# A change to a kernel

A Trainium2 kernel in Tile for eight cores. Each change is traced through the code before it is run; then its result is given, and at the end why.

## The inputs

From the reference program:

~~~python
kernel_name = 'mk_flamingo_gated_d1_seqx_r4_fb8cf6'
~~~

The reference program's inputs, by name, type and shape, before any split over the cores:

~~~text
x: bfloat16 [16, 256, 512]
ctx_2048: bfloat16 [16, 256, 512]
g_xattn: bfloat16 [1]
g_ffn: bfloat16 [1]
L0_xattn_ssm_kernel: bfloat16 [32, 512]
L0_xattn_D: bfloat16 [32]
L0_ffn_conv_w: bfloat16 [512, 2]
L0_ffn_Wq: bfloat16 [512, 256]
L0_ffn_Wk: bfloat16 [512, 256]
L0_ffn_Wv: bfloat16 [512, 512]
L0_ffn_Wg: bfloat16 [512, 512]
L0_ffn_router_w: bfloat16 [16, 32, 2]
L0_ffn_Wout: bfloat16 [512, 512]
~~~

## The kernel

This version passes the check below.

~~~python
import ml_dtypes
import numpy as np
import concourse.bass as bass
import concourse.tile as tile
from concourse import mybir
F32 = mybir.dt.float32
I32 = mybir.dt.int32
BF16 = mybir.dt.bfloat16
F16 = mybir.dt.float16
ACT = mybir.ActivationFunctionType
ALU = mybir.AluOpType
AX = mybir.AxisListType
P = 128
L = 512
NH = 4
NB = 16
EPS = 1e-5
ORDER = (1, 2, 3, 0)
DORDER = (1, 2, 3, 0, 4)
class Buf:
    def __init__(self, tag=None, cap=0, make=None, fifo=False):
        self.tag, self.cap, self.make, self.fifo = tag, cap, make, fifo
        self.tile = None
        self.users = []
    def __getitem__(self, k):
        return self.tile[k]
class Op:
    __slots__ = ("eng", "dur", "fn", "deps", "outs", "bufs", "n", "rank", "ready", "end", "left", "lat", "head")
class Plan:
    def __init__(self):
        self.ops, self.wr, self.rd = [], {}, {}
    def op(self, eng, dur, fn, r=(), w=(), touch=(), after=(), lat=0, head=0):
        o = Op()
        o.eng, o.dur, o.fn, o.n, o.lat, o.head = eng, dur, fn, len(self.ops), lat, head
        deps = set(after)
        for k in r:
            if k in self.wr:
                deps.add(self.wr[k])
        for k in w:
            if k in self.wr:
                deps.add(self.wr[k])
            deps.update(self.rd.get(k, ()))
        for k in r:
            self.rd.setdefault(k, []).append(o)
        for k in w:
            self.wr[k] = o
            self.rd[k] = []
        o.deps = deps
        o.bufs = {k[0] if isinstance(k, tuple) else k for k in (*r, *w, *touch)}
        o.bufs = {b for b in o.bufs if isinstance(b, Buf) and b.tag}
        for b in o.bufs:
            b.users.append(o)
        self.ops.append(o)
        return o
    def run(self, bias, look):
        ops = self.ops
        for o in ops:
            o.outs, o.left, o.ready = [], len(o.deps), 0
        for o in ops:
            for d in o.deps:
                d.outs.append(o)
        def gap(a, b):
            return a.lat + (GAP_SAME.get(a.eng, 0) if a.eng == b.eng else GAP)
        for o in reversed(ops):
            o.rank = o.dur + max([gap(o, q) + q.rank for q in o.outs], default=o.lat)
        prio = {o: o.rank - bias * o.head for o in ops}
        free, slots, alive, left = {}, {}, {}, {}
        for o in ops:
            for b in o.bufs:
                slots.setdefault(b.tag, [0] * b.cap)
                left[b] = len(b.users)
        order_of = {}
        for o in ops:
            for b in sorted(o.bufs, key=id):
                if b.fifo and b not in order_of.setdefault(b.tag, []):
                    order_of[b.tag].append(b)
        ready = {o for o in ops if not o.left}
        out = []
        while ready:
            best = {}
            for o in ready:
                t = max(free.get(o.eng, 0), o.ready)
                ok = True
                for b in o.bufs:
                    if b not in alive:
                        fr = slots[b.tag]
                        if not fr or (b.fifo and order_of[b.tag][0] is not b):
                            ok = False
                            break
                        t = max(t, min(fr) + GAP)
                if ok:
                    best.setdefault(o.eng, []).append((t, o))
            assert best, "no operation can be placed: " + str(len(ready))
            pick = None
            for eng, c in best.items():
                t0 = min(t for t, _ in c)
                t, o = max((e for e in c if e[0] <= t0 + look), key=lambda e: (prio[e[1]], -e[1].n))
                if pick is None or t < pick[0]:
                    pick = (t, o)
            t, o = pick
            ready.remove(o)
            for b in o.bufs:
                if b not in alive:
                    fr = slots[b.tag]
                    fr.remove(min(fr))
                    if b.fifo:
                        order_of[b.tag].pop(0)
                    alive[b] = 0
                left[b] -= 1
                alive[b] = max(alive[b], t + o.dur)
                if not left[b]:
                    slots[b.tag].append(alive[b])
            o.end = t + o.dur
            free[o.eng] = o.end
            out.append(o)
            for q in o.outs:
                q.left -= 1
                q.ready = max(q.ready, o.end + gap(o, q))
                if not q.left:
                    ready.add(q)
        assert len(out) == len(ops)
        return out
PE, AC, DV, PL, DM, IN = "pe", "act", "dve", "pool", "dma", "in"
GAP = 180
GAP_SAME = {DV: 130, AC: 180, PL: 150, PE: 0}
BIAS = 9000
LOOK = 100
POOL_Z2 = (1, 2)
POOL_M1 = (0, 1)
def input_shard_spec():
    core = ("core_a", "core_b", "hbm")
    return {
        "x": (None, core, None),
        "ctx_2048": (None, core, None),
        "L0_xattn_ssm_kernel": (core, None),
        "L0_xattn_D": (core,),
    }
def _consts():
    p = np.arange(P)
    b = p % NB
    j = p // NB
    eye = np.eye(P, dtype=np.float32)
    same = j[:, None] == j[None, :]
    mask = (same & (b[:, None] <= b[None, :])).astype(np.float32)
    mask64 = np.concatenate([mask[:64, :64], mask[64:, 64:]], 0)
    tri = (p[::-1, None] <= p[None, :]).astype(np.float32)
    blk = p[:, None] // 32 == p[None, :] // 32
    cen = eye - blk.astype(np.float32) / 32.0
    sel = (p[:, None] // 32 == np.arange(4)[None, :]).astype(np.float32)
    inv = 1.0 / 10000.0 ** (np.arange(0, 16, 2, dtype=np.float32) / 16.0)
    ang = b[:, None].astype(np.float32) * inv[None, :]
    cos, sin = np.cos(ang), np.sin(ang)
    cc = np.concatenate([cos, cos], 1)
    ss = np.concatenate([-sin, sin], 1)
    lp1 = (b[:, None] + 1).astype(np.float32)
    return np.concatenate([eye, eye, tri, mask, cen, cc, ss, sel, -sel, lp1, eye[::-1], mask64], 1).astype(np.float16)
C_TRI, C_MASK, C_CEN, C_CC, C_SS, C_SEL, C_LP, C_FLIP, C_M64 = 256, 384, 512, 640, 656, 672, 680, 681, 809
def kernel(tc, ins, outs):
    nc = tc.nc
    x, ctx = ins["x"], ins["ctx_2048"]
    out = outs[0]
    cst = _consts()
    NC_ = cst.shape[1]
    ctab = nc.inline_tensor(cst)
    itab = nc.inline_tensor(np.eye(P, dtype=np.float32).astype(ml_dtypes.bfloat16))
    kpad = nc.dram_tensor("kpad", [1, 2 * P], BF16)
    with tc.tile_pool(name="const", bufs=1) as cp, \
            tc.tile_pool(name="work", bufs=2) as wp, \
            tc.tile_pool(name="small", bufs=3) as sp, \
            tc.tile_pool(name="psx", bufs=1, space=bass.MemoryType.PSUM) as px:
        def bank(tag, cap, dt=F32, n=512, fifo=False):
            return Buf("ps_" + tag, cap, lambda: px.tile([P, n], dt, tag=tag, bufs=cap, name=tag), fifo)
        def work(name, shape, dt=F16, cap=2, fifo=False):
            return Buf(name, cap, lambda: wp.tile([P] + shape, dt, tag=name, bufs=cap, name=name), fifo)
        ctx_sb = cp.tile([P, NH, L], BF16, name="ctx_sb")
        x_sb = cp.tile([P, NH, L], BF16, name="x_sb")
        zer = cp.tile([1, P], BF16, name="zer")
        cb = cp.tile([P, NC_], F16, name="cb")
        toep = cp.tile([P, NH, L], F16, name="toep")
        toepr = cp.tile([P, NH, L], BF16, name="toepr")
        dvec = cp.tile([P, NH], BF16, name="dvec")
        gv = cp.tile([P, 2], BF16, name="gv")
        wqk = cp.tile([P, 4, 512], BF16, name="wqk")
        wv = cp.tile([P, 4, 512], BF16, name="wv")
        wg = cp.tile([P, 4, 512], BF16, name="wg")
        wo = cp.tile([P, 4, 512], BF16, name="wo")
        cw = cp.tile([P, 4, 2], BF16, name="cw")
        rwc = cp.tile([P, 4, 2], BF16, name="rwc")
        ka = ins["L0_xattn_ssm_kernel"][:, :]
        kp = kpad[:, :]
        def row_view(t, h, n=1):
            return t[:, 8 * h:8 * h + 8, :].rearrange("b j l -> j b l")
        def load_w(eng, dst, name):
            eng.dma_start(out=dst, in_=ins[name][:, :].rearrange("(t p) n -> p t n", p=P))
        def load_toep(eng, h):
            if h:
                src = bass.AP(ka.tensor, ka.offset + h * L - (P - 1), [[1, P], [1, L]])
                eng.dma_start(out=toepr[:, h, :], in_=src)
            else:
                eng.dma_start(out=toepr[:, h, P:], in_=bass.AP(ka.tensor, ka.offset + 1, [[1, P], [1, L - P]]))
                eng.dma_start(out=toepr[:, h, 0:P], in_=bass.AP(kp.tensor, kp.offset + 1, [[1, P], [1, P]]))
        h0 = ORDER[0]
        identb = cp.tile([P, P], BF16, name="identb")
        nc.scalar.dma_start(out=ctx_sb[:, h0, :], in_=row_view(ctx, h0))
        nc.sync.dma_start(out=identb[:], in_=itab[:, :])
        load_toep(nc.sync, h0)
        nc.scalar.dma_start(out=x_sb[:, h0, :], in_=row_view(x, h0))
        nc.sync.dma_start(out=cb[:], in_=ctab[:, :])
        nc.gpsimd.dma_start(out=dvec[:], in_=ins["L0_xattn_D"][:].partition_broadcast(P))
        nc.gpsimd.dma_start(out=gv[:, 0:1], in_=ins["g_xattn"][:].partition_broadcast(P))
        nc.gpsimd.dma_start(out=gv[:, 1:2], in_=ins["g_ffn"][:].partition_broadcast(P))
        nc.gpsimd.memset(zer[:], 0.0)
        nc.gpsimd.dma_start(out=kp[:, 0:P], in_=zer[:])
        nc.gpsimd.dma_start(out=kp[:, P:2 * P], in_=ka[0:1, 0:P])
        load_w(nc.sync, wv[:], "L0_ffn_Wv")
        h = ORDER[1]
        nc.sync.dma_start(out=ctx_sb[:, h, :], in_=row_view(ctx, h))
        nc.sync.dma_start(out=x_sb[:, h, :], in_=row_view(x, h))
        load_toep(nc.sync, h)
        nc.sync.dma_start(out=rwc[:], in_=ins["L0_ffn_router_w"][:, :, :].rearrange("(t a) d r -> (a d) t r", a=4))
        nc.sync.dma_start(out=cw[:], in_=ins["L0_ffn_conv_w"][:, :].rearrange("(t p) k -> p t k", p=P))
        load_w(nc.sync, wqk[:, :, 0:256], "L0_ffn_Wq")
        load_w(nc.sync, wqk[:, :, 256:512], "L0_ffn_Wk")
        load_w(nc.sync, wg[:], "L0_ffn_Wg")
        for h in ORDER[2:]:
            nc.sync.dma_start(out=ctx_sb[:, h, :], in_=row_view(ctx, h))
            nc.sync.dma_start(out=x_sb[:, h, :], in_=row_view(x, h))
            load_toep(nc.sync, h)
        load_w(nc.sync, wo[:], "L0_ffn_Wout")
        ieye = cb[:, 0:256]
        ident = cb[:, 0:128]
        tri = cb[:, C_TRI:C_TRI + P]
        flip = cb[:, C_FLIP:C_FLIP + P]
        maskb = cb[:, C_MASK:C_MASK + P]
        mask64 = cb[:, C_M64:C_M64 + 64]
        ccb = cb[:, C_CC:C_CC + 16]
        ssb = cb[:, C_SS:C_SS + 16]
        lp1 = cp.tile([P, 1], F32, name="lp1")
        dvf = cp.tile([P, NH], F32, name="dvf")
        tg = cp.tile([P, 2], F32, name="tg")
        mhalf = cp.tile([P, 1], F32, name="mhalf")
        qn = cp.tile([P, 4, NH, L], F16, name="qn")
        cwf = cp.tile([P, 4, 2], F32, name="cwf")
        dg = cp.tile([P, 2, 4, P], F16, name="dg")
        w2 = cp.tile([P, 2, 4, 16], F16, name="w2")
        wvc = cp.tile([P, 4, 512], F16, name="wvc")
        cenb = cp.tile([P, P], BF16, name="cenb")
        rsel = cp.tile([P, 4, 2, 4], BF16, name="rsel")
        wvT = cp.tile([P, 4, 512], BF16, name="wvT")
        xtp = [cp.tile([P, 4, 8, 17], F16, name="xtp%d" % c) for c in range(NH)]
        every = {c: [cp.tile([P, 8, w], BF16, name="every%d_%d" % (c, i)) for i in range(512 // w)]
                 for c in ORDER for w in (256 if c == ORDER[-1] else 512,)}
        plan = Plan()
        V, S, G, T = nc.vector, nc.scalar, nc.gpsimd, nc.tensor
        head = [0]
        def op(eng, dur, fn, r=(), w=(), touch=(), after=(), lat=0):
            def emit(o):
                for b in o.bufs:
                    if b.tile is None:
                        b.tile = b.make()
                fn()
            return plan.op(eng, dur, emit, r, w, touch, after, lat, head[0])
        def arrives(ns, *keys):
            plan.op("in%d" % len(plan.ops), ns, lambda o: None, (), keys)
        for i, (h, tc_, tx, tt) in enumerate(zip(ORDER, (2900, 6700, 11600, 12700), (4000, 7200, 12000, 13200), (3400, 7500, 12400, 13700))):
            arrives(tc_, ("ctx", h))
            arrives(tx, ("x", h))
            arrives(tt, ("toepr", h))
        arrives(2300, "identb")
        arrives(4700, "cb")
        arrives(3900, "dvec")
        arrives(6300, "gv")
        arrives(6200, "wv")
        arrives(7800, "rwc")
        arrives(8000, "cw")
        arrives(9600, "wqk")
        arrives(11200, "wg")
        arrives(15200, "wo")
        op(DV, 70, lambda: V.tensor_copy(dvf[:], dvec[:]), ["dvec"], ["dvf"])
        op(AC, 95, lambda: S.activation(tg[:], gv[:], ACT.Tanh), ["gv"], ["tg"])
        op(PL, 41, lambda: G.memset(mhalf[:], -0.5), [], ["mhalf"])
        op(PL, 124, lambda: G.tensor_copy(lp1[:], cb[:, C_LP:C_LP + 1]), ["cb"], ["lp1"])
        def newton(v, n, y):
            a = work("nwa%d" % n, [n], F32, 3)
            op(DV, 80, lambda: V.tensor_scalar(y[:].bitcast(I32), v[:].bitcast(I32), -0.5, 0x5F3759DF, ALU.mult, ALU.add), [v], [y])
            for _ in range(3):
                op(DV, 80, lambda: V.tensor_tensor(a[:], y[:], y[:], ALU.mult), [y], [a])
                op(DV, 80, lambda: V.scalar_tensor_tensor(a[:], a[:], -0.5, v[:], ALU.mult, ALU.mult), [a, v], [a])
                op(DV, 80, lambda: V.scalar_tensor_tensor(y[:], a[:], 1.5, y[:], ALU.add, ALU.mult), [a, y], [y])
        def ln(src, srckey, i, touch=()):
            s6, mv, v, y = work("s6", [6], F32, 3), work("mv", [2], F32, 4), work("v1", [1], F32, 3), work("r1", [1], F32, 4)
            op(DV, 600, lambda: V.bn_stats(s6[:], src()), [srckey], [s6])
            op(DV, 75, lambda: V.bn_aggr(mv[:], s6[:]), [s6], [mv])
            op(DV, 70, lambda: V.tensor_scalar(v[:], mv[:, 1:2], EPS, None, ALU.add), [mv], [v])
            if i in (0, NH - 1):
                newton(v, 1, y)
            else:
                op(PL, 505, lambda: G.tensor_tensor(y[:], v[:], mhalf[:], ALU.pow), [v, "mhalf"], [y])
            return mv, y
        def toeplitz(i, h):
            t0 = work("t0", [P], F16, 2)
            op(DV, 135, lambda: V.tensor_tensor(t0[:], toepr[:, h, 0:P], tri, ALU.mult), [("toepr", h), "cb"], [t0])
            op(DV, 263, lambda: V.scalar_tensor_tensor(toep[:, h, 0:P], flip, dvf[:, h:h + 1], t0[:], ALU.mult, ALU.add),
               [t0, "dvf", "cb"], [("toep", h, 0)])
            if i:
                op(PL, 443, lambda: G.tensor_copy(toep[:, h, P:L], toepr[:, h, P:L]), [("toepr", h)], [("toep", h, 1)])
            else:
                op(DV, 169, lambda: V.tensor_copy(toep[:, h, P:L], toepr[:, h, P:L]), [("toepr", h)], [("toep", h, 1)])
        def qprep(i, h):
            mv, y = ln(lambda: x_sb[:, h, :], ("x", h), i)
            rs = work("rs", [1], F32, 3)
            op(DV, 130, lambda: V.tensor_scalar(rs[:], y[:], tg[:, 0:1], None, ALU.mult), [y, "tg"], [rs])
            op(DV, 323, lambda: V.tensor_scalar(qn[:, 0, h, :], x_sb[:, h, :], mv[:, 0:1], rs[:], ALU.subtract, ALU.mult),
               [("x", h), mv, rs], [("q", h, 0)])
            for d in range(1, 4):
                if i == 0:
                    rp = bank("m", 4)
                    def f1(d=d, rp=rp):
                        T.matmul(rp[:], ieye[:, 16 * d:16 * d + P], qn[:, 0, h, :], start=True, stop=True)
                    def f2(d=d, rp=rp):
                        S.copy(qn[:, d, h, :], rp[:])
                    op(PE, 263, f1, [("q", h, 0), "cb"], [rp])
                    op(AC, 478, f2, [rp], [("q", h, d)])
                else:
                    def f3(d=d):
                        k = 16 * d
                        nc.sync.dma_start(out=qn[0:P - k, d, h, :], in_=qn[k:P, 0, h, :])
                        nc.sync.dma_start(out=qn[P - k:P, d, h, :], in_=qn[0:k, 0, h, :])
                    op(DM, 1100, f3, [("q", h, 0)], [("q", h, d)], lat=2000)
        xs = {}
        def xattn(i, h):
            cr = work("cr", [L], BF16, 3, True)
            ca = ctx_sb[:, h, :]
            back = bass.AP(ca.tensor, ca.offset + P - 1, [list(ca.ap[0]), [P, 4], [-1, P]])
            eng, o, dur = (G, PL, 550) if i else (V, DV, 202)
            op(o, dur, lambda: eng.tensor_copy(cr[:].rearrange("p (k c) -> p k c", k=4), back), [("ctx", h)], [cr])
            tp = bank("t", 1, BF16, 1024)
            def transp():
                tpv = tp[:, 0:768].rearrange("p (k c) -> p k c", k=4)
                for k in range(4):
                    src = cr[:, P * k:P * k + P]
                    T.transpose(tpv[:, k, 0:128], src, identb[:])
                    T.transpose(tpv[:, k, 128:192], src, identb[:, 0:64])
            op(PE, 400, transp, [cr, "identb"], [tp])
            cT = work("cT", [4, 192], F16, 2, True)
            op(AC, 691, lambda: S.copy(cT[:], tp[:, 0:768].rearrange("p (k c) -> p k c", k=4)), [tp], [cT])
            kv = work("kv", [5, 4, P], F16, 2, True)
            for d in DORDER:
                def f(d=d):
                    V.tensor_tensor(kv[:, d, :, :], cT[:, :, 0:P], cT[:, :, 16 * d:16 * d + P], ALU.mult)
                op(DV, 335, f, [cT], [(kv, d)])
            toeplitz(i, h)
            qprep(i, h)
            acc = bank("acc", 1, fifo=True)
            first = op(PE, 263, lambda: T.matmul(acc[:], identb[:], x_sb[:, h, :], start=True, stop=False),
                       [("x", h), "identb"], [(acc, 0)])
            adds = []
            def reduce(d, z, last=False):
                def f():
                    T.matmul(acc[:], ieye[:, P - 16 * d:2 * P - 16 * d] if d else ident, z[:], start=False, stop=last)
                adds.append(op(PE, 263, f, [z, "cb"], [(acc, 1)] if last else [], [acc], [first] + (adds if last else [])))
            z2s = {}
            for n, d in enumerate(DORDER):
                y = bank("y", 2, fifo=True)
                def conv(d=d, y=y):
                    for k in range(4):
                        T.matmul(y[:, P * k:L], kv[:, d, k, :], toep[:, h, 0:L - P * k], start=(k == 0), stop=(k == 3))
                op(PE, 670, conv, [(kv, d), ("toep", h, 0), ("toep", h, 1)], [y])
                ysb = work("ysb", [L], F16, 4, True)
                def evac(y=y, ysb=ysb):
                    S.copy(ysb[:], y[:])
                op(AC, 478, evac, [y], [ysb])
                z = work("z", [L], F16, 6, True)
                def gate(z=z, ysb=ysb):
                    V.tensor_tensor(z[:], ysb[:], qn[:, 0, h, :], ALU.mult)
                op(DV, 335, gate, [ysb, ("q", h, 0)], [z])
                if d:
                    reduce(d, z, n == 4)
                else:
                    z2s[0] = z
                if 1 <= d <= 3:
                    z2 = z2s[d] = work("z2", [L], F16, 6, True)
                    e, o, dur = (G, PL, 1107) if d in POOL_Z2 else (V, DV, 335)
                    def gate2(z2=z2, ysb=ysb, d=d, e=e):
                        e.tensor_tensor(z2[:], ysb[:], qn[:, d, h, :], ALU.mult)
                    op(o, dur, gate2, [ysb, ("q", h, d)], [z2])
                if d in (2, 0):
                    pair = (1, 2) if d == 2 else (3, 0)
                    a, b = z2s[pair[0]], z2s[pair[1]]
                    def add(a=a, b=b):
                        G.tensor_tensor(a[:], a[:], b[:], ALU.add)
                    op(PL, 1107, add, [a, b], [a])
                    reduce(0, a)
            x1 = work("x1", [L], F16, 4)
            mv, y = ln(lambda: acc[:], (acc, 1), i)
            nb = work("nb", [1], F32, 3)
            op(DV, 70, lambda: V.scalar_tensor_tensor(nb[:], mv[:, 0:1], -1.0, y[:], ALU.mult, ALU.mult), [mv, y], [nb])
            xn = work("xn", [L], F16, 2)
            op(AC, 664, lambda: S.activation(xn[:], acc[:], ACT.Identity, bias=nb[:], scale=y[:]), [(acc, 1), nb, y], [xn])
            op(AC, 478, lambda: S.copy(x1[:], acc[:]), [(acc, 1)], [x1])
            xs[h] = (x1, xn)
        def prep_conv():
            for c in range(NH):
                def f0(c=c):
                    G.memset(xtp[c][:, :, :, 0:1], 0.0)
                op(PL, 141, f0, [], [("xtp0", c)])
            op(PL, 130, lambda: G.tensor_copy(cwf[:], cw[:]), ["cw"], ["cwf"])
            for k in range(2):
                for t in range(4):
                    def f1(k=k, t=t):
                        G.tensor_scalar(dg[:, k, t, :], ident, cwf[:, t, k:k + 1], None, ALU.mult)
                    op(PL, 574, f1, ["cwf", "cb"], [("dg", k, t)])
        def prep_v():
            op(PL, 230, lambda: G.tensor_copy(cenb[:], cb[:, C_CEN:C_CEN + P]), ["cb"], ["cenb"])
            op(PL, 195, lambda: G.tensor_tensor(
                rsel[:], rwc[:].unsqueeze(3).to_broadcast([P, 4, 2, 4]),
                cb[:, C_SEL:C_SEL + 8].rearrange("p (r a) -> p r a", r=2).unsqueeze(1).to_broadcast([P, 4, 2, 4]), ALU.mult),
               ["rwc", "cb"], ["rsel"])
            for u in range(4):
                tp = bank("m", 4, BF16, 512)
                def f1(u=u, tp=tp):
                    for t in range(4):
                        T.transpose(tp[:, P * t:P * t + P], wv[:, t, P * u:P * u + P], identb[:])
                def f2(u=u, tp=tp):
                    S.copy(wvT[:, u, :], tp[:])
                op(PE, 270, f1, ["wv", "identb"], [tp])
                op(AC, 478, f2, [tp], [("wvT", u)])
            w2p = bank("m", 4)
            for t in range(4):
                cps = bank("m", 4)
                def f3(t=t, cps=cps):
                    for u in range(4):
                        lhs = wvT[:, u, P * t:P * t + P]
                        T.matmul(cps[:, P * u:P * u + P], lhs, cenb[:], start=True, stop=True)
                        for r in range(2):
                            T.matmul(w2p[:, 16 * t + 4 * u:16 * t + 4 * u + 4], lhs, rsel[:, u, r, :], start=(r == 0), stop=(r == 1))
                def f4(t=t, cps=cps):
                    S.copy(wvc[:, t, :], cps[:])
                op(PE, 450, f3, [("wvT", u) for u in range(4)] + ["cenb", "rsel"], [cps, (w2p, t)])
                op(AC, 478, f4, [cps], [("wvc", t)])
            w2v = lambda: w2p[:, 0:64].rearrange("p (t a) -> p t a", t=4)
            op(DV, 131, lambda: V.tensor_copy(w2[:, 0], w2v()), [(w2p, t) for t in range(4)], ["w2h"])
            op(DV, 135, lambda: V.tensor_tensor(w2[:, 1], w2v(), w2[:, 0], ALU.subtract), [(w2p, t) for t in range(4)] + ["w2h"], ["w2"])
        def ffn(i, c):
            last = i == NH - 1
            x1, xn = xs[c]
            xp = xtp[c]
            xt = bank("t", 1, F16, 1024)
            def tr():
                for t in range(4):
                    T.transpose(xt[:, P * t:P * t + P], xn[:, P * t:P * t + P], ident)
            op(PE, 270, tr, [xn, "cb"], [xt])
            op(AC, 478, lambda: S.copy(xp[:, :, :, 1:17], xt[:, 0:512].rearrange("p (t j b) -> p t j b", t=4, j=8)), [xt], [("xtp", c)])
            hps = bank("m", 4)
            def cv():
                for t in range(4):
                    sl = slice(P * t, P * t + P)
                    T.matmul(hps[:, sl], dg[:, 1, t, :], xp[:, t, :, 1:17], start=True, stop=False)
                    T.matmul(hps[:, sl], dg[:, 0, t, :], xp[:, t, :, 0:16], start=False, stop=True)
            op(PE, 540, cv, [("xtp", c), ("xtp0", c)] + [("dg", k, t) for k in range(2) for t in range(4)], [hps])
            hT = work("hT", [4, P], F16, 3)
            op(AC, 478, lambda: S.activation(hT[:].rearrange("p t n -> p (t n)"), hps[:], ACT.Silu), [hps], [hT])
            dps = bank("m", 4)
            def rt_():
                for t in range(4):
                    for e in range(2):
                        T.matmul(dps[:, 0:16], hT[:, t, :], w2[:, e, t, :], start=(t == 0 and e == 0), stop=(t == 3 and e == 1))
            op(PE, 200, rt_, [hT, "w2"], [dps])
            def proj(w, key):
                ps = bank("m", 4)
                def f():
                    for t in range(4):
                        T.matmul(ps[:], hT[:, t, :], w[:, t, :], start=(t == 0), stop=(t == 3))
                op(PE, 1060, f, [hT] + key, [ps])
                return ps
            qkps = proj(wqk, ["wqk"])
            sgn = work("sgn", [16], F16, 3)
            op(DV, 85, lambda: V.tensor_scalar(sgn[:], dps[:, 0:16], 0.0, 2.0, ALU.is_ge, ALU.mult), [dps], [sgn])
            op(DV, 85, lambda: V.tensor_scalar(sgn[:], sgn[:], -1.0, None, ALU.add), [sgn], [sgn])
            th = work("th", [16], F32, 3)
            op(AC, 64, lambda: S.activation(th[:], dps[:, 0:16], ACT.Tanh, scale=0.5), [dps], [th])
            op(PE, 30, lambda: T.matmul(dps[:, 32:48], maskb, sgn[:], start=True, stop=True), [sgn, "cb"], [(dps, 1)])
            nsc = work("nsc", [16], F32, 3)
            op(DV, 85, lambda: V.tensor_tensor(nsc[:], dps[:, 32:48], sgn[:], ALU.mult), [(dps, 1), sgn], [nsc])
            qk = work("qk", [512], F16, 2)
            op(AC, 264, lambda: S.activation(qk[:, 0:256], qkps[:, 0:256], ACT.Silu), [qkps], [(qk, 0)])
            op(AC, 264, lambda: S.copy(qk[:, 256:512], qkps[:, 256:512]), [qkps], [(qk, 1)])
            m1, mm2, qk2 = work("m1", [512], F16, 2), work("mm2", [512], F16, 2), work("qk2", [32, 2, 16], F16, 2)
            tq = bank("t", 1, F16, 1024)
            qkT = work("qkT", [2, 4, P], F16, 2)
            for e in range(2):
                def half(t, e=e):
                    return t[:, 256 * e:256 * e + 256].rearrange("p (h f) -> p h f", f=16)
                eng, o, dur = (V, DV, 202) if (last or e not in POOL_M1) else (G, PL, 560)
                q4 = lambda e=e: qk[:, 256 * e:256 * e + 256].rearrange("p (h s f) -> p h s f", s=2, f=8)
                m4 = lambda e=e: mm2[:, 256 * e:256 * e + 256].rearrange("p (h s f) -> p h s f", s=2, f=8)
                def f1(e=e, eng=eng, half=half):
                    eng.tensor_tensor(half(m1), half(qk), ccb.unsqueeze(1).to_broadcast([P, 16, 16]), ALU.mult)
                def f2(e=e, q4=q4, m4=m4):
                    V.tensor_tensor(m4()[:, :, 0, :], q4()[:, :, 1, :], ssb[:, 0:8].unsqueeze(1).to_broadcast([P, 16, 8]), ALU.mult)
                def f3(e=e, q4=q4, m4=m4):
                    V.tensor_tensor(m4()[:, :, 1, :], q4()[:, :, 0, :], ssb[:, 8:16].unsqueeze(1).to_broadcast([P, 16, 8]), ALU.mult)
                def f4(e=e, half=half):
                    V.tensor_tensor(qk2[:, 16 * e:16 * e + 16, 0, :], half(m1), half(mm2), ALU.add)
                def f5(e=e):
                    V.tensor_tensor(qk2[:, 16 * e:16 * e + 16, 1, :], qk2[:, 16 * e:16 * e + 16, 0, :],
                                    sgn[:].unsqueeze(2).to_broadcast([P, 16, 16]), ALU.mult)
                def f6(e=e):
                    qkf = qk2[:].rearrange("p h s f -> p (h s f)")
                    for g in range(4):
                        sl = slice(512 * e + P * g, 512 * e + P * g + P)
                        T.transpose(tq[:, sl], qkf[:, sl], ident)
                def f7(e=e):
                    S.copy(qkT[:, e, :, :].rearrange("p g n -> p (g n)"), tq[:, 512 * e:512 * e + 512])
                op(o, dur, f1, [(qk, e), "cb"], [(m1, e)])
                op(DV, 130, f2, [(qk, e), "cb"], [(mm2, e, 0)])
                op(DV, 130, f3, [(qk, e), "cb"], [(mm2, e, 1)])
                op(DV, 200, f4, [(m1, e), (mm2, e, 0), (mm2, e, 1)], [(qk2, e, 0)])
                op(DV, 335, f5, [(qk2, e, 0), sgn], [(qk2, e, 1)])
                op(PE, 270, f6, [(qk2, e, 0), (qk2, e, 1), "cb"], [(tq, e)])
                op(AC, 478, f7, [(tq, e)], [(qkT, e)])
            gps = proj(wg, ["wg"])
            gsb = work("gsb", [512], F16, 2)
            op(AC, 478, lambda: S.activation(gsb[:], gps[:], ACT.Silu), [gps], [gsb])
            vps = proj(wvc, [("wvc", t) for t in range(4)])
            vsb = work("vsb", [512], F16, 2)
            op(AC, 478, lambda: S.copy(vsb[:], vps[:]), [vps], [vsb])
            ta, ta2, tat, tb, tb2 = [work(n, [16], F32, 3) for n in ("ta", "ta2", "tat", "tb", "tb2")]
            op(PL, 176, lambda: G.tensor_tensor(ta[:], th[:], sgn[:], ALU.mult), [th, sgn], [ta])
            op(PL, 245, lambda: G.tensor_scalar(ta[:], ta[:], 1.0, None, ALU.add), [ta], [ta])
            op(PL, 176, lambda: G.tensor_tensor(ta2[:], ta[:], ta[:], ALU.mult), [ta], [ta2])
            op(PL, 245, lambda: G.tensor_scalar(tat[:], ta[:], tg[:, 1:2], None, ALU.mult), [ta, "tg"], [tat])
            op(PL, 245, lambda: G.tensor_scalar(tb[:], nsc[:], lp1[:], 8.0 * EPS ** 0.5, ALU.add, ALU.mult), [nsc, "lp1"], [tb])
            op(PL, 176, lambda: G.tensor_tensor(tb2[:], tb[:], tb[:], ALU.mult), [tb], [tb2])
            ss = work("ss", [4, 4, 64], BF16, 2)
            ops = bank("m", 4)
            for r in range(4):
                sb = bank("m", 4)
                def f1(r=r, sb=sb):
                    for g in range(4):
                        for a in range(2):
                            sl = slice(64 * a, 64 * a + 64)
                            T.matmul(sb[sl, 64 * g:64 * g + 64], qkT[32 * r:32 * r + 32, 1, g, sl],
                                     qkT[32 * r:32 * r + 32, 0, g, sl], start=True, stop=True)
                def f2(r=r, sb=sb):
                    V.tensor_tensor(ss[:, r, :, :], sb[:, 0:256].rearrange("p (g n) -> p g n", g=4),
                                    mask64.unsqueeze(1).to_broadcast([P, 4, 64]), ALU.mult)
                op(PE, 270, f1, [(qkT, 0), (qkT, 1)], [sb])
                op(DV, 335, f2, [sb, "cb"], [(ss, r)])
            for r in range(4):
                def f3(r=r):
                    for g in range(4):
                        hd = 4 * g + r
                        for a in range(2):
                            sl = slice(64 * a, 64 * a + 64)
                            T.matmul(ops[sl, 32 * hd:32 * hd + 32], ss[sl, r, g, :], vsb[sl, 32 * hd:32 * hd + 32], start=True, stop=True)
                op(PE, 200, f3, [(ss, r), vsb], [(ops, r)])
            allops = [(ops, r) for r in range(4)]
            sq, og = work("sq", [512], F32, 2), work("og", [512], F32, 2)
            op(AC, 478, lambda: S.activation(sq[:], ops[:], ACT.Square), allops, [sq])
            vr, ro = work("vr", [16], F32, 3), work("ro", [16], F32, 3)
            op(DV, 602, lambda: V.tensor_tensor(og[:], ops[:], gsb[:], ALU.mult), allops + [gsb], [og])
            op(DV, 602, lambda: V.tensor_reduce(vr[:], sq[:].rearrange("p (h d) -> p h d", d=32), AX.X, ALU.add), [sq], [vr])
            op(DV, 85, lambda: V.scalar_tensor_tensor(vr[:], vr[:], 1.0 / 32.0, ta2[:], ALU.mult, ALU.mult), [vr, ta2], [vr])
            op(DV, 85, lambda: V.tensor_tensor(vr[:], vr[:], tb2[:], ALU.add), [vr, tb2], [vr])
            newton(vr, 16, ro)
            op(DV, 85, lambda: V.tensor_tensor(ro[:], ro[:], tat[:], ALU.mult), [ro, tat], [ro])
            go, goT = work("go", [512], F16, 2), work("goT", [4, P], F16, 2)
            op(DV, 602, lambda: V.tensor_tensor(go[:].rearrange("p (h d) -> p h d", d=32), og[:].rearrange("p (h d) -> p h d", d=32),
                                                ro[:].unsqueeze(2).to_broadcast([P, 16, 32]), ALU.mult), [og, ro], [go])
            gt = bank("t", 1, F16, 1024)
            def trg():
                for t in range(4):
                    T.transpose(gt[:, P * t:P * t + P], go[:, P * t:P * t + P], ident)
            op(PE, 270, trg, [go, "cb"], [gt])
            op(AC, 478, lambda: S.copy(goT[:].rearrange("p t n -> p (t n)"), gt[:, 0:512]), [gt], [goT])
            fps = bank("m", 4)
            def fin():
                T.matmul(fps[:], ident, x1[:], start=True, stop=False)
                for t in range(4):
                    T.matmul(fps[:], goT[:, t, :], wo[:, t, :], start=False, stop=(t == 3))
            op(PE, 1320, fin, [goT, x1, "wo", "cb"], [fps])
            mine = work("mine", [512], BF16, 2)
            w = 256 if last else 512
            for k in range(512 // w):
                sl = slice(k * w, k * w + w)
                ev = every[c][k]
                def send(k=k, sl=sl, ev=ev):
                    recv = cc.sems[i + k]
                    inc = cc.remote_dma_broadcast_einops(ev[:], mine[:, sl], remote_sem=recv, repeat="R p f -> S p R f")
                    cc.wait_inc(recv, inc, acquire=[ev[:]])
                    for r in range(8):
                        nc.sync.dma_start(out=row_view(out, 4 * r + c)[:, :, sl], in_=ev[:, r, :])
                def cpy(sl=sl):
                    S.copy(mine[:, sl], fps[:, sl])
                op(AC, 478 if w == 512 else 264, cpy, [fps], [(mine, k)])
                op(PL, 250, send, [(mine, k)], [("out", c, k)], lat=9000)
        for i, h in enumerate(ORDER):
            head[0] = i
            xattn(i, h)
            if i == 0:
                prep_conv()
                prep_v()
            ffn(i, h)
        with tc.collective(replica_groups=[list(range(8))], shared_outs=[e[:] for c in ORDER for e in every[c]], sems=NH + 1) as cc:
            ET = mybir.EngineType
            with tc.manual_schedule(engines={ET.PE, ET.Activation, ET.DVE, ET.Pool}):
                for o in plan.run(BIAS, LOOK):
                    o.fn(o)
~~~

## The check

Each version is built for the chip and then run in the instruction-level simulator with its race detector on. The run must end, and the outputs must be finite and agree with the reference within bounds. A version can fail by a data race, a semaphore race, a deadlock, NaN or inf, wrong values, a read of memory that it has not written, or a refusal by the build. The simulator fills memory that was never written with NaN and refuses most reads of bytes that still belong to an earlier tile. Tile gives a tile its slot at its first write; tiles of one tag take their slots in the order in which the code first writes them, while other ready work may be reordered; a deadlock over slots is found when the kernel is built.

## Change 1, to the kernel above

~~~diff
--- before.py
+++ after.py
@@ -589,8 +589,8 @@
                     recv = cc.sems[i + k]
                     inc = cc.remote_dma_broadcast_einops(ev[:], mine[:, sl], remote_sem=recv, repeat="R p f -> S p R f")
                     cc.wait_inc(recv, inc, acquire=[ev[:]])
-                    for r in range(8):
-                        nc.sync.dma_start(out=row_view(out, 4 * r + c)[:, :, sl], in_=ev[:, r, :])
+                    ov = out[:, :, :].rearrange("b (r h j) l -> h j b r l", r=8, j=8)
+                    nc.sync.dma_start(out=ov[c][:, :, :, sl], in_=ev[:].rearrange("(j b) r f -> j b r f", b=16))
                 def cpy(sl=sl):
                     S.copy(mine[:, sl], fps[:, sl])
                 op(AC, 478 if w == 512 else 264, cpy, [fps], [(mine, k)])
~~~

### Trace

1. One hunk, inside `send`. The loop of eight `nc.sync.dma_start(out=row_view(out, 4 * r + c)[:, :, sl], in_=ev[:, r, :])` is replaced by one copy. `ov` is a view of `out` (DRAM), split as `"b (r h j) l -> h j b r l"`. The source is `ev[:].rearrange("(j b) r f -> j b r f", b=16)`, an SBUF tile of `every[c][k]`. No PSUM bank, pool tag or named semaphore changes.

2. Row indices. Question: does the new view name the same rows? `row_view(out, 4 * r + c)` takes rows 8(4r+c) to 8(4r+c)+7, that is 32r + 8c + j. With r=8 and j=8, and 256 rows per batch entry (8 ranks by 4 heads by 8), h has size 4 and row = 32r + 8h + j. At h = c = 1, r = 0, j = 0 both give row 8. At c = 3, r = 4, j = 5 both give 157. At c = 0, r = 7, j = 7 both give 231. The rows agree.

3. Partition indices. The old source partition p runs over `j b` with b inner, so p = 16j + b. The new `(j b)` with b=16 gives the same p. Partition 0 is j=0, b=0; partition 37 is j=2, b=5; partition 127 is j=7, b=15. As a mathematical map the values agree.

4. Columns and shapes. For c = 1, 2, 3, w = 512, k = 0, `sl` = 0:512, and both sides are [8, 16, 8, 512]. For c = 0, w = 256 and k = 0, 1, `sl` is 0:256 then 256:512, and both are [8, 16, 8, 256]. Element counts match at 524288 and 262144. Nothing runs out of bounds.

5. Ordering. Question: does the merged read start before all ranks have written `ev`? `cc.wait_inc(recv, inc, acquire=[ev[:]])` still precedes it and acquires the whole tile, whereas each old copy read one r slice. The semaphores used are `cc.sems[i + k]`: 0, 1, 2 for the first three heads, then 3 and 4, within `NH + 1` = 5. No wait is removed. The written regions of `out` are disjoint across c and k, so no new race appears.

6. Source access pattern. A row of `ev` per partition is 8w elements. The new view is [16 rows, 8], [1 row, 16], [w, 8], [1, w]: dim 0 steps 16 partitions and dim 1 steps one partition. The old `ev[:, r, :]` was [row, 128], [1, w], with every partition in dim 0. The Trainium skill's DMA page (Bandwidth & Descriptors) says that an SBUF-side pattern whose non-leading dim steps whole partitions is mis-addressed, since the partition comes from dim 0 alone. Written literally, the new operand is such a pattern; only if j and b are folded back to [row, 128] does it become ordinary. The folding is arithmetically possible (16 rows = 16 times 1 row), but the printed lines do not show it happening.

7. Destination access pattern. With L = 512 and 256 rows per b, the steps are j: 512, b: 131072, r: 16384, l: 1. No neighbouring pair folds: 16·131072 is not 512, 8·16384 equals 131072 but that makes b and r foldable as (b r).

8. Correction to step 7: folding b (outer) and r (inner) needs b's step to equal 8 times r's step, and 131072 = 8·16384, so they do fold, to [512, 8], [16384, 128], [1, 512]. The source cannot fold b with j and with r at once for matching pieces: its j and b fold to 128 partitions, and for its full width r and f fold too. Matching the two sides piece by piece therefore needs the four dims j, b, r, l. Every other printed plain copy, such as `row_view(x, h)` and the `load_w` views, needs at most three. The new copy is the only four-dim one, and also the only one with an explicitly split partition dim. Whether the builder takes four dims is not printed, and the Trainium skill does not say.

9. Engine neighbours. Sync still issues the copy after the wait. The slowest dim is 8, so fewer engines carry it, which affects time only. Descriptors are one per run: 1024 in all, far under 65,535 per engine.

10. Weighing. The values, rows and order are right. The single weak place is the operand form: a split partition dim beside r and l, four dims deep on both sides. That operand is expected to be met at build, before any value matters; a pass would rest on the copy being accepted and j, b being folded into dim 0. A refusal is the likelier forecast, with mis-addressed values behind it.

Verdict before the run: the build refuses it (chance of passing: 41 in 100).

### Result

The version read memory that it had not written, or went out of bounds.

~~~text
concourse.bass_interp.WorkerFailure: Worker process crashed during simulation: 1 (exit code 1), 3 (exit code 1), 6 (exit code 1), 7 (exit code 1), 8 (exit code 1)
Worker 1 raised ValueError: every1_0_167: access pattern [[65536, 8], [512, 128], [1, 512]] at element offset 0, with 2-byte elements, spans bytes [0, 131072) of each partition, counted from the tensor's first byte there, but the tensor's bytes there are [0, 8192). On trn2 a run past the end does not wrap into the next partition: it lands on whatever is allocated after the tensor in the same one. Keep the access inside the tensor, or allocate one tensor that covers the whole range
(The other workers' errors are in this exception's `raised`, and on stderr.)
~~~

## Trying a fix

Step 6 found it: `every1_0_167` is `ev`, where `b` (4096, 16) and `r` (512, 8) folded into [512, 128] under [65536, 8], hence 131072 bytes against 8192. The source line must keep all 128 partitions in dim 0; no other printed copy splits an SBUF tile's partitions.

~~~diff
--- before.py
+++ after.py
@@ -591,5 +591,5 @@
                     cc.wait_inc(recv, inc, acquire=[ev[:]])
                     ov = out[:, :, :].rearrange("b (r h j) l -> h j b r l", r=8, j=8)
-                    nc.sync.dma_start(out=ov[c][:, :, :, sl], in_=ev[:].rearrange("(j b) r f -> j b r f", b=16))
+                    nc.sync.dma_start(out=ov[c][:, :, :, sl], in_=ev[:])
                 def cpy(sl=sl):
                     S.copy(mine[:, sl], fps[:, sl])
~~~

`ev[:]` keeps its 128 partitions in dim 0 and walks p = 16j + b, then r, then f, the element order of `ov[c]`. The passing kernel already pairs a [8, 16, w] DRAM view with a [128, w] tile slice, so unequal shapes of one count are accepted there. The new risk is a pairing of [8, 16, 8, w] with [128, 8, w]: the builder may ask for matching dims or refuse four. The DRAM side folds to three, which makes a pass likely. Chance of passing: 85 in 100.

The patched version passed the check.

The run confirms that the builder takes `in_=ev[:]` against `ov[c][:, :, :, sl]` and that the values agree; the patched version was not run on a chip. The two dangers named in the forecast, a demand for matching dims and a refusal of four, did not appear. The patch cures the fault, adds no order and gives up nothing of the change: one copy still replaces eight.

## Why change 1 failed

The Trainium skill's DMA page gives the rule: the partition comes from dim 0 only, and later steps run inside that partition's row. Before the change, `ev[:, r, :]` kept every partition in dim 0. The page says such a pattern builds and runs on trn2 but mis-addresses, so a chip would likely store unrelated SBUF bytes in `out`; this was not run.

The trace in hindsight. Step 6 reached the cause: it cited the partition rule and saw that dim 1 steps one partition. It then left the matter open on a fold of j and b, and never carried the rule to a byte count. Step 4's "Nothing runs out of bounds" is false on the source side: it compares shapes and element counts, not the bytes that the later dims span in one partition.

Step 8 counts four dims for matching the two sides. In flat steps the failing source folds b with r, and the destination folds b with r too, so j, (b r) and l match in three.

Step 9's 1024 runs are right for each copy, whether 512 or 256 wide, but "fewer engines carry it" does not follow: the old destination's slowest dim, j, was already 8.

Step 10 chose a build refusal over mis-addressed access with no printed limit behind it, although the skill row that step 6 cites says that the form builds and runs. The patched version keeps the four-dim destination `ov[c][:, :, :, sl]` and passes, so the depth suspected in step 8 was not a fault there.

To carry over. When a change splits the partition dim of an SBUF tile in a DMA operand, write out the steps with only dim 0 moving partitions, and compare the bytes that the later dims span with the tile's bytes per partition.
